# A change to a kernel

A Trainium2 kernel in Tile for eight cores. Each change is traced through the code before it is run; then its result is given, and at the end why.

## The inputs

From the reference program:

~~~python
kernel_name = 'mk_xattn_ffn_d2_seqx_r4_5add20'
~~~

The reference program's inputs, by name, type and shape, before any split over the cores:

~~~text
x: bfloat16 [4, 512, 256]
ctx_1024: bfloat16 [4, 512, 256]
L0_xattn_W_diff: bfloat16 [256, 256]
L0_xattn_b_diff: bfloat16 [256]
L0_xattn_ln_g: bfloat16 [256]
L0_xattn_ln_b: bfloat16 [256]
L0_xattn_W1: bfloat16 [1024, 256]
L0_xattn_b1: bfloat16 [1024]
L0_xattn_W2: bfloat16 [256, 1024]
L0_xattn_b2: bfloat16 [256]
L0_ffn_W_in: bfloat16 [256, 256]
L0_ffn_b_in: bfloat16 [256]
L0_ffn_W_gate: bfloat16 [256, 8]
L0_ffn_b_gate: bfloat16 [8]
L0_ffn_W1: bfloat16 [8, 256, 1024]
L0_ffn_b1: bfloat16 [8, 1024]
L0_ffn_W2: bfloat16 [8, 1024, 256]
L0_ffn_b2: bfloat16 [8, 256]
L0_ffn_W_out: bfloat16 [256, 256]
L0_ffn_b_out: bfloat16 [256]
L1_xattn_Wq: bfloat16 [256, 256]
L1_xattn_bq: bfloat16 [256]
L1_xattn_Wk: bfloat16 [256, 256]
L1_xattn_bk: bfloat16 [256]
L1_xattn_Wv: bfloat16 [256, 256]
L1_xattn_bv: bfloat16 [256]
L1_xattn_Wo: bfloat16 [256, 256]
L1_xattn_bo: bfloat16 [256]
L1_ffn_w_red: bfloat16 [256, 16]
L1_ffn_wg: bfloat16 [8, 16]
L1_ffn_W1: bfloat16 [8, 256, 512]
L1_ffn_b1: bfloat16 [8, 512]
L1_ffn_W2: bfloat16 [8, 512, 256]
L1_ffn_b2: bfloat16 [8, 256]
~~~

## The kernel

This version passes the check below. Parts that the changes do not touch are left out, as marked.

~~~python
import contextlib
import concourse.bass as bass
import concourse.tile as tile
from concourse import mybir
from concourse.masks import make_identity
ACT = mybir.ActivationFunctionType
OP = mybir.AluOpType
AX = mybir.AxisListType
F32 = mybir.dt.float32
F16 = mybir.dt.float16
BF = mybir.dt.bfloat16
P = 128
S_LIM = 75.0
def input_shard_spec():
    b = (("core_a", "core_b"), None, None)
    return {"x": b, "ctx_1024": b}
def kernel(tc, ins, outs):
    nc = tc.nc
    with (
        tc.tile_pool(name="wt", bufs=1) as wt,
        tc.tile_pool(name="act", bufs=1) as sb,
        tc.tile_pool(name="work", bufs=2) as wk,
        tc.tile_pool(name="big", bufs=4) as big,
        tc.tile_pool(name="tp", bufs=2, space=bass.MemoryType.PSUM) as tpp,
    ):
        body(nc, tc, ins, outs, wt, sb, wk, big, tpp)
def body(nc, tc, ins, outs, wt, sb, wk, big, tpp):
    pe, dve, act, pool, sp = nc.tensor, nc.vector, nc.scalar, nc.gpsimd, nc.sync
    pools = contextlib.ExitStack()
    psp = pools.enter_context(tc.tile_pool(name="ps", bufs=2, space=bass.MemoryType.PSUM))
    ppp = pools.enter_context(tc.tile_pool(name="pp", bufs=2, space=bass.MemoryType.PSUM))
    pss = pools.enter_context(tc.tile_pool(name="pss", bufs=1, space=bass.MemoryType.PSUM))
    def pp_():
        return ppp.tile([P, 512], F32, tag="pp", name="pp")
    def ps():
        return psp.tile([P, 512], F32, tag="ps", name="ps")
    def tp(dt=F16):
        return tpp.tile([P, 1024], dt, tag="tp", name="tp")
    order = contextlib.ExitStack()
    order.enter_context(tc.manual_schedule())
    half = wt.tile([P, 1], F32, name="half")
    pool.memset(half[:], 0.5)
    mhalf = wt.tile([P, 8], F32, name="mhalf")
    pool.memset(mhalf[:], -0.5)
    idf = wt.tile([P, P], F32, name="idf")
    make_identity(nc, idf[:])
    wqp = wt.tile([P, 2, 16, 32], BF, name="wqp")
    wkp = wt.tile([P, 2, 16, 32], BF, name="wkp")
    bqp = wt.tile([1, 16, 32], BF, name="bqp")
    bkp = wt.tile([1, 16, 32], BF, name="bkp")
# ... lines 51 to 53 left out
    ones = wt.tile([1, 512], F16, name="ones")
# ... lines 55 to 59 left out
    xt = sb.tile([P, 4, 256], BF, name="xt")
    ct = sb.tile([P, 4, 256], BF, name="ct")
# ... lines 62 to 64 left out
    warm = wt.tile([P, 1], F32, name="warm")
    act.activation(out=warm[:], in_=half[:], func=ACT.Tanh)
    def load_w(name, k, n, eng=sp, tag=None):
        t = wt.tile([P, k, n], BF, tag=tag or "w_" + name, name="w_" + name)
        eng.dma_start(out=t[:], in_=ins[name].rearrange("(k p) n -> p k n", p=P))
        return t
    def load_wT(name, k, n, src=None, dst=None):
        t = dst if dst is not None else wt.tile([P, k, n], BF, tag="wT_" + name, name="wT_" + name)[:]
        sp.dma_start_transpose(out=t, in_=ins[name][:, :] if src is None else src)
        return t
    row = {}
    def load_row(n, eng):
        t = wt.tile([1, 256], BF, name="row_" + n)
        eng.dma_start(out=t[:], in_=ins[n].rearrange("(o n) -> o n", o=1))
        row[n] = t[:]
    col_off = {}
    def load_cols(t, n, cnt, r, eng):
        src = ins[n]
        if len(src.shape) == 2:
            src = src.rearrange("e h -> (e h)")
        eng.dma_start(out=t[r:r + cnt, :], in_=src.rearrange("(k p) -> k p", p=P))
        col_off[n] = r
    def load_small(n, shape, src, eng=sp):
        t = wt.tile(shape, BF, name="s_" + n)
        eng.dma_start(out=t[:], in_=src)
        return t
    wdT = load_wT("L0_xattn_W_diff", 2, 256)
    ctT = sb.tile([P, 2, 512], BF, name="ctT")
# ... lines 93 to 97 left out
    bc = sb.tile([P, 3, 256], BF, name="bc")
# ... lines 99 to 101 left out
    rowsA = wt.tile([16, 128], BF, name="rowsA")
# ... lines 103 to 116 left out
    rowsB = wt.tile([96, 128], BF, name="rowsB")
# ... lines 118 to 120 left out
    for e in range(8):
        a = wt.tile([P, 2, 1024], BF, tag=f"mw1_{e}", name=f"mw1_{e}")
        sp.dma_start(out=a[:], in_=ins["L0_ffn_W1"][e].rearrange("(k p) n -> p k n", p=P))
        b = wt.tile([P, 8, 256], BF, tag=f"mw2_{e}", name=f"mw2_{e}")
# ... lines 125 to 136 left out
    id16 = wt.tile([P, P], F16, name="id16")
    dve.tensor_copy(out=id16[:], in_=idf[:])
    idb = wt.tile([P, P], BF, name="idb")
    dve.tensor_copy(out=idb[:], in_=idf[:])
    def rsqrt(out, in_, n):
        pool.tensor_tensor(out=out, in0=in_, in1=mhalf[0:in_.shape[0], 0:n], op=OP.pow)
    def ln_stats(src, n, tag, make=None):
        st = wk.tile([P, n, 6], F32, tag="st" + tag, name="st")
        mv = wk.tile([P, n, 2], F32, tag="mv" + tag, name="mv")
        ve = wk.tile([P, n], F32, tag="ve" + tag, name="ve")
        rs = wk.tile([P, n], F32, tag="rs" + tag, name="rs")
        def aggr(i):
            dve.bn_aggr(out=mv[:, i, :], in_=st[:, i, :])
            dve.tensor_scalar(out=ve[:, i:i + 1], in0=mv[:, i, 1:2], scalar1=1e-5, scalar2=None, op0=OP.add)
            rsqrt(rs[:, i:i + 1], ve[:, i:i + 1], 1)
# ... lines 152 to 158 left out
    LCLIP = -18.420680743952367
    CL = 256e-8
    TT = sb.tile([P, 2, 4, 256], F32, tag="T1", name="TT")
    TK, TQ = TT[:, 0], TT[:, 1]
    LL = sb.tile([P, 2, 4, 256], F16, tag="L8", name="LL")
    LK, LQ = LL[:, 0], LL[:, 1]
    sums = wk.tile([P, 8], F32, name="sums")
    S = wk.tile([P, 8], F32, name="S")
    lnS = wk.tile([P, 8], F32, name="lnS")
    lim = wk.tile([P, 8], F32, name="lim")
    shf = wk.tile([P, 4], F32, name="shf")
    rinv = wk.tile([P, 8], F32, name="rinv")
    ab = wk.tile([P, 2, 8], F32, name="ab")
    nmr = wk.tile([P, 4], F32, name="nmr")
    lr = sb.tile([P, 4, 256], F16, tag="lr", name="lr")
    diff = sb.tile([P, 2, 256], F16, name="diff")
    st = wk.tile([P, 4, 6], F32, name="st4")
    mv = wk.tile([P, 4, 2], F32, name="mv4")
    ve = wk.tile([P, 4], F32, name="ve4")
    rs = wk.tile([P, 4], F32, name="rs4")
    qown = sb.tile([P, 2, 256], F32, tag="ra", name="qown")
    base = sb.tile([P, 2, 256], F32, tag="rb", name="base")
    xb = sb.tile([P, 2, 256], F32, name="xb")
# ... lines 182 to 191 left out
    for q in range(2):
        w = slice(2 * q, 2 * q + 2)
        if q == 1:
            dve.reduce_sum(out=sums[:, 4:6], in_=TK[:, 0:2, :], axis=AX.X)
        dve.scalar_tensor_tensor(out=nmr[:, w], in0=mv[:, w, 0], scalar=-1.0, in1=rs[:, w], op0=OP.mult, op1=OP.mult)
        for i in (2 * q, 2 * q + 1):
            act.activation(out=TQ[:, i, :], in_=xt[:, i, :], func=ACT.Tanh, bias=nmr[:, i:i + 1], scale=rs[:, i:i + 1], accum_out=sums[:, i:i + 1])
    dve.reduce_sum(out=sums[:, 6:8], in_=TK[:, 2:4, :], axis=AX.X)
    for wsrc, wdst, bsrc, bdst in ((wk_, wkp, "L1_xattn_bk", bkp), (wq_, wqp, "L1_xattn_bq", bqp)):
        for k in range(2):
# ... lines 202 to 211 left out
    blk = wt.tile([P, P], BF, name="blk")
    pool.memset(blk[:], 0.0)
    hsel = wt.tile([P, 64], BF, name="hsel")
    pool.memset(hsel[:], 0.0)
    for j in range(4):
        pool.memset(blk[32 * j:32 * j + 32, 32 * j:32 * j + 32], 1.0)
        pool.memset(hsel[32 * j:32 * j + 32, j::20], 1.0)
    bq16 = wt.tile([1, 512], BF, name="bq16")
    pool.tensor_scalar(out=bq16[:], in0=bqpf, scalar1=0.0625, scalar2=None, op0=OP.mult)
    vA = sb.tile([P, 4, 16, 17], F16, name="vA")
    pool.memset(vA[:], 1.0)
    slot = wt.tile([P, 2, P], F16, name="slot")
    pool.iota(slot[:], pattern=[[P, 2], [1, P]], base=-512, channel_multiplier=0, allow_small_or_imprecise_dtypes=True)
    upper = wt.tile([P, P], F16, name="upper")
    pool.memset(upper[:], 1.0)
    pool.affine_select(out=upper[:], in_=upper[:], compare_op=OP.is_gt, fill=0.0, base=0, pattern=[[1, P]], channel_multiplier=-1)
    bq4 = wt.tile([4, 4, 32], BF, name="bq4")
    pool.memset(bq4[:], 0.0)
    sp.dma_start(out=bq4[:, :, 0:16], in_=ins["L1_xattn_bq"].rearrange("(g h d) -> g h d", h=4, d=16))
    blk4 = wt.tile([4, 512], F16, name="blk4")
# ... lines 232 to 234 left out
    allone = wt.tile([P, P], F16, name="allone")
    pool.memset(allone[:], 1.0)
    ecst = wt.tile([P, 16], F32, name="ecst")
    pool.memset(ecst[:], 2.718281828459045)
    vW = sb.tile([P, 4, 256], F16, name="vW")
# ... lines 240 to 243 left out
    kT = sb.tile([P, 4, 512], F16, name="kT")
    def kT_mm(g):
        p = ps()
        for d in range(2):
            pe.matmul(out=p[:], lhsT=wkpf[:, d, g * P:(g + 1) * P], rhs=ctT[:, d, :], start=(d == 0), stop=(d == 1))
        return p
# ... lines 250 to 257 left out
    for i in range(2):
        kp = wk.tile([P, 256], F32, name="kp")
        qp = wk.tile([P, 256], F32, name="qp")
# ... lines 261 to 265 left out
    for i in range(2):
        for d in range(2):
            pe.transpose(out=t[:, d * 256 + i * P:d * 256 + (i + 1) * P], in_=diff[:, i, d * P:(d + 1) * P], identity=id16[:])
    diffT = sb.tile([P, 2, 256], F16, name="diffT")
    act.copy(out=diffT[:].rearrange("p a b -> p (a b)"), in_=t[:, 0:512])
    dve.tensor_scalar(out=lim[:], in0=lnS[:], scalar1=LCLIP, scalar2=None, op0=OP.add)
    dve.tensor_tensor(out=shf[:], in0=lnS[:, 0:4], in1=lnS[:, 4:8], op=OP.subtract)
    lrT = sb.tile([P, 2, 512], F16, tag="lrT", name="lrT")
    psc = pss.tile([P, 2, 2, 256], F32, tag="pss", name="psc")
    mn = wk.tile([P, 3, 2], F32, name="mn")
    SC = 1.0 / (16.0 * 256.0)
    act.copy(out=vW[:, 0:2, :].rearrange("p a b -> p (a b)"), in_=pv2[0][:])
    for q in range(2):
# ... lines 279 to 282 left out
        for i in range(2):
            for d in range(2):
                pe.transpose(out=t[:, d * 256 + i * P:d * 256 + (i + 1) * P], in_=lr[:, 2 * q + i, d * P:(d + 1) * P], identity=id16[:])
        act.copy(out=lrT[:, :, q * 256:(q + 1) * 256], in_=t[:, 0:512].rearrange("p (d n) -> p d n", d=2))
        if q == 0:
            act.copy(out=vW[:, 2:4, :].rearrange("p a b -> p (a b)"), in_=pv2[1][:])
        if q == 1:
            dve.tensor_reduce(out=mn[:, 0, :], in_=psc[:, 0], axis=AX.X, op=OP.min)
            dve.tensor_scalar(out=mn[:, 0, :], in0=mn[:, 0, :], scalar1=SC, scalar2=None, op0=OP.mult)
        for i in range(2):
            for d in range(2):
                pe.matmul(out=psc[:, q, i, :], lhsT=diffT[:, d, i * P:(i + 1) * P], rhs=lrT[:, d, q * 256:(q + 1) * 256], start=(d == 0), stop=(d == 1))
    dve.tensor_tensor(out=base[:].rearrange("p a b -> p (a b)"), in0=pv2[0][:], in1=qown[:].rearrange("p a b -> p (a b)"), op=OP.add)
    dve.tensor_reduce(out=mn[:, 1, :], in_=psc[:, 1], axis=AX.X, op=OP.min)
    dve.scalar_tensor_tensor(out=mn[:, 2, :], in0=mn[:, 1, :], scalar=SC, in1=mn[:, 0, :], op0=OP.mult, op1=OP.min)
    pk0 = kT_mm(0)
# ... lines 299 to 303 left out
    wc0 = wt.tile([P, 2, 16], F16, name="wc0")
# ... lines 305 to 307 left out
    e0 = sb.tile([P, 2, 512], F16, tag="lr", name="e0")
    rsum = wk.tile([P, 2], F32, name="rsum")
    nri = wk.tile([P, 2], F32, name="nri")
    eT = sb.tile([P, 4, 256], F16, tag="lrT", name="eT")
    f = sb.tile([P, 2, 256], F32, tag="rc", name="f")
# ... lines 313 to 315 left out
    for i in range(2):
        for m in range(4):
            pe.transpose(out=te[i][:, m * P:(m + 1) * P], in_=e0[:, i, m * P:(m + 1) * P], identity=id16[:])
    cols = {"A": wt.tile([P, 14], F32, name="colsA"), "B": wt.tile([P, 96], F32, name="colsB")}
    dve.tensor_copy(out=eT[:, :, 0:P], in_=te[0][:, 0:512].rearrange("p (m n) -> p m n", m=4))
# ... lines 321 to 324 left out
    for i in range(2):
        for m in range(4):
            pe.matmul(out=pvs[i][:, 0:256], lhsT=eT[:, m, i * P:(i + 1) * P], rhs=vW[:, m, :], start=(m == 0), stop=(m == 3))
        if i == 0:
            t = tp(BF)
            pe.transpose(out=t[:, 0:14], in_=rowsA[0:14, :], identity=idb[0:14, 0:14])
            pe.transpose(out=t[:, 128:224], in_=rowsB[:], identity=idb[0:96, 0:96])
    pbk = tpp.tile([P, 512], F32, tag="tp", name="pbk")
    for g in range(4):
# ... lines 334 to 337 left out
    bkc = wt.tile([P, 4], F32, name="bkc")
    act.copy(out=bkc[:], in_=pbk[:, 0:4])
    def kT_ev(g, p):
        act.activation(out=kT[:, g, :], in_=p[:], func=ACT.Identity, bias=bkc[:, g:g + 1])
    kT_ev(0, pk0)
    kT_ev(1, pk1)
    hn = sb.tile([P, 2, 256], F16, name="hn")
    hT = sb.tile([P, 2, 256], F16, name="hT")
    def make_f(i):
        dve.scalar_tensor_tensor(out=f[:, i, :], in0=pvs[i][:, 0:256], scalar=nri[:, i:i + 1], in1=base[:, i, :], op0=OP.mult, op1=OP.add)
# ... lines 348 to 352 left out
    def col(n, j):
        o = col_off[n] + j
        return cols["B" if n in ("L0_ffn_b1", "L1_ffn_b1") else "A"][:, o:o + 1]
    def transpose_tok(src16, evac):
        t = tp()
        for i in range(2):
            for d in range(2):
                pe.transpose(out=t[:, d * 256 + i * P:d * 256 + (i + 1) * P], in_=src16[:, i, d * P:(d + 1) * P], identity=id16[:])
        evac(t)
    def transpose_halves(src16, evacs):
        for d in range(2):
            t = tp()
            for i in range(2):
                pe.transpose(out=t[:, i * P:(i + 1) * P], in_=src16[:, i, d * P:(d + 1) * P], identity=id16[:])
            evacs[d](t[:, 0:256])
    def normed(src, mv, rs, out):
        for i in range(2):
            dve.tensor_scalar(out=out[:, i, :], in0=src[:, i, :], scalar1=mv[:, i, 0:1], scalar2=rs[:, i:i + 1], op0=OP.subtract, op1=OP.mult)
    normed(f, mv, rs, hn)
    binb = wt.tile([P, 2], BF, name="binb")
# ... lines 373 to 380 left out
    bg = wt.tile([1, 8], F32, name="bg")
    dve.tensor_tensor(out=bg[:], in0=p[0:1, 0:8], in1=bgate[:], op=OP.add)
    bgr = wt.tile([1, 16], F16, name="bgr")
    dve.tensor_copy(out=bgr[:, 0:8], in_=bg[:])
    dve.tensor_tensor(out=bgr[:, 8:16], in0=bg[:], in1=bgr[:, 0:8], op=OP.subtract)
    mid = sb.tile([P, 8, 256], F16, tag="T1", name="mid")
    po2 = pss.tile([P, 2, 512], F32, tag="pss", name="po2")
    for i in range(2):
        pe.matmul(out=po2[:, i, 0:256], lhsT=ones[:, 0:P], rhs=row["L0_xattn_b2"], start=True, stop=False)
    def mlp_w2(k2):
        for k in (2 * k2, 2 * k2 + 1):
            for i in range(2):
                pe.matmul(out=po2[:, i, 0:256], lhsT=mid[:, k, i * P:(i + 1) * P], rhs=wx2T[:, k, :], start=False, stop=(k == 7))
    for k2 in range(4):
        p = [ps(), pp_()]
        for kk in range(2):
            k = k2 * 2 + kk
# ... lines 398 to 407 left out
    o = sb.tile([P, 2, 256], F32, tag="ra", name="o")
    def make_o(i):
        dve.tensor_tensor(out=o[:, i, :], in0=po2[:, i, 0:256], in1=f[:, i, :], op=OP.add)
    mv, rs = ln_stats(o, 2, "o", make_o)
    qq = wt.tile([P, 4, P], BF, name="qq")
    qf = sb.tile([P, 4, P], F32, tag="lr", name="qf")
# ... lines 414 to 422 left out
    for i2 in range(2):
        p = ps()
        for ii in range(2):
            i = i2 * 2 + ii
# ... lines 427 to 431 left out
    kz = wk.tile([P, 4, 512], BF, name="kz", bufs=1)
    for g in range(4):
        if g % 2 == 0:
            kf = sb.tile([P, 2, 512], BF, tag=("lr", "lrT")[g // 2], name="kf")
        p = ps() if g < 2 else pp_()
        pe.matmul(out=p[:], lhsT=qq[:, g, :], rhs=kT[:, g, :], start=True, stop=True)
        act.copy(out=kf[:, g % 2, :], in_=p[:])
        kzs.append((g, kf))
    x1 = sb.tile([P, 2, 256], F32, tag="rb", name="x1")
    for i in range(2):
        dve.scalar_tensor_tensor(out=o[:, i, :], in0=o[:, i, :], scalar=mv[:, i, 0:1], in1=bc[:, 1, :], op0=OP.subtract, op1=OP.mult)
    def make_x1(i, rs=rs):
        dve.scalar_tensor_tensor(out=x1[:, i, :], in0=o[:, i, :], scalar=rs[:, i:i + 1], in1=xb[:, i, :], op0=OP.mult, op1=OP.add)
    def logits(hiT, loT, wc, bias, lg):
        p = ps()
        for i in range(2):
            pi = p[:, i * 16:(i + 1) * 16]
            if bias is not None:
                pe.matmul(out=pi, lhsT=ones[:, 0:P], rhs=bias[:], start=True, stop=False)
            for d in range(2):
                pe.matmul(out=pi, lhsT=hiT[:, d, i * P:(i + 1) * P], rhs=wc[:, d, :], start=(bias is None and d == 0), stop=False)
            for d in range(2):
                pe.matmul(out=pi, lhsT=loT[:, d, i * P:(i + 1) * P], rhs=wc[:, d, :], start=False, stop=(d == 1))
        dve.tensor_reduce(out=lg[:], in_=p[:, 0:32].rearrange("p (i a e) -> p i e a", i=2, a=2), axis=AX.X, op=OP.add)
    mv, rs = ln_stats(x1, 2, "r0", make_x1)
    for g, kf in kzs:
        pool.tensor_tensor(out=kz[:, g, :], in0=kf[:, g % 2, :], in1=kT[:, g, :], op=OP.mult)
    hi = wk.tile([P, 2, 256], F16, tag="xhi", bufs=1, name="xhi")
    lo = wk.tile([P, 2, 256], F16, tag="xlo", bufs=1, name="xlo")
    xc = wk.tile([P, 2, 256], F32, tag="xn", bufs=1, name="xc")
    for i in range(2):
        dve.tensor_scalar(out=hi[:, i, :], in0=x1[:, i, :], scalar1=mv[:, i, 0:1], scalar2=rs[:, i:i + 1], op0=OP.subtract, op1=OP.mult)
    hiT = sb.tile([P, 2, 256], F16, name="hiT")
    loT = sb.tile([P, 2, 256], F16, name="loT")
# ... lines 466 to 469 left out
    tT = sb.tile([P, 2, 256], F16, name="tT")
# ... lines 471 to 481 left out
    psp = pools.enter_context(tc.tile_pool(name="ps1", bufs=4, space=bass.MemoryType.PSUM, reuse_waits="tile"))
    accp = pools.enter_context(tc.tile_pool(name="accp", bufs=1, space=bass.MemoryType.PSUM))
    md0 = sb.tile([P, 8, 256], F16, tag="T1", name="md0")
    def dense_w1(k2):
        p = ps()
        for kk in range(2):
            k = k2 * 2 + kk
# ... lines 489 to 497 left out
    lg = wk.tile([P, 2, 8], F32, tag="lg", name="lg")
    mx8 = wk.tile([P, 2, 8], F32, name="mx8")
    route = sb.tile([P, 2, 8], F32, name="route")
    ex = wk.tile([P, 2, 8], F32, name="ex")
    den = wk.tile([P, 2], F32, name="den")
    lgm = wk.tile([P, 2, 8], F32, name="lgm")
    msk = wk.tile([P, 2, 8], F16, name="msk")
    posx = sb.tile([P, 2, 8], F32, name="posx")
    t16 = sb.tile([P, 2, 256], F16, name="t16")
# ... lines 507 to 516 left out
    dense_w1(3)
    p = ps()
    for i in range(2):
        sl = p[:, i * 256:(i + 1) * 256]
# ... lines 521 to 523 left out
    act.copy(out=t16[:].rearrange("p a b -> p (a b)"), in_=p[:])
    p = ps()
    pe.matmul(out=p[:, 0:8], lhsT=upper[:], rhs=msk[:, 0, :], start=True, stop=True)
    pe.matmul(out=p[:, 8:16], lhsT=allone[:], rhs=msk[:, 0, :], start=True, stop=False)
# ... lines 528 to 531 left out
    def ring(shape, name, bufs, part):
        return wk.tile(shape, F16, tag=name + "2" * part, bufs=1 if part else bufs, name=name)
    def onehot(e, part=0):
        oh = ring([P, 2, P], "oh", 4, part)
        for i in range(2):
            dve.tensor_scalar(out=oh[:, i, :], in0=slot[:, part, :], scalar1=posx[:, i, e:e + 1], scalar2=None, op0=OP.is_equal)
        ohs[e] = oh
    def weigh(e, part=0):
        ohw = ring([P, 2, P], "ohw", 4, part)
        pool.tensor_tensor(out=ohw[:], in0=ohs[e][:] if e else id16[:].unsqueeze(1).to_broadcast([P, 2, P]), in1=route[:, :, e:e + 1].to_broadcast([P, 2, P]), op=OP.mult)
        ohws[e] = ohw
    def gather_x(e, part=0):
        p = ps()
        for d in range(2):
            for i in range(2):
                pe.matmul(out=p[:, d * P:(d + 1) * P], lhsT=t16[:, i, d * P:(d + 1) * P], rhs=ohs[e][:, i, :], start=(i == 0), stop=(i == 1))
        xe = ring([P, 2, P], "xe", 3, part)
        act.copy(out=xe[:].rearrange("p a b -> p (a b)"), in_=p[:, 0:256])
        xes[e] = xe
    def first(e, part=0):
        md = sb.tile([P, 8, P], F16, tag="L8", name="md") if part else big.tile([P, 8, P], F16, tag="big", name="md")
        for k4 in range(2):
            p = ps()
            for kk in range(4):
                k = k4 * 4 + kk
                for d in range(2):
                    pe.matmul(out=p[:, kk * P:(kk + 1) * P], lhsT=mw1[e][:, d, k * P:(k + 1) * P], rhs=xes[e][:, d, :], start=(d == 0), stop=(d == 1))
            for kk in range(4):
                k = k4 * 4 + kk
                b = col("L0_ffn_b1", e * 8 + k)
                if k4 == 1:
                    dve.tensor_scalar(out=md[:, k, :], in0=p[:, kk * P:(kk + 1) * P], scalar1=b, scalar2=0.0, op0=OP.add, op1=OP.max)
                else:
                    act.activation(out=md[:, k, :], in_=p[:, kk * P:(kk + 1) * P], func=ACT.Relu, bias=b)
        mdl[e] = md
    def second(e, part=0):
        p = ps()
        for k in range(8):
            pe.matmul(out=p[:, 0:256], lhsT=mdl[e][:, k, :], rhs=mw2[e][:, k, :], start=(k == 0), stop=(k == 7))
        y = ring([P, 256], "y", 3, part)
        act.copy(out=y[:], in_=p[:, 0:256])
        ys[e] = y
    def turn(e, part=0):
        if not part:
            sel[e] = ring([P, 256], "sel", 4, 0)
            sp.dma_start_transpose(out=sel[e][:].rearrange("p (i n) -> p i n", i=2), in_=ohws[e][:].rearrange("p i n -> p (i n)"))
            return
        t = tp()
        for i in range(2):
            pe.transpose(out=t[:, i * P:(i + 1) * P], in_=ohws[e][:, i, :], identity=id16[:])
        s = ring([P, 256], "sel", 3, part)
        dve.tensor_copy(out=s[:], in_=t[:, 0:256])
        sel[e] = s
    accP = [accp.tile([P, 512], F32, tag=f"accP{d}", name=f"accP{d}") for d in range(2)]
    def scatter(e, last=False):
        for d in range(2):
            pe.matmul(out=accP[d][:, 0:256], lhsT=ys[e][:, d * P:(d + 1) * P], rhs=sel[e][:], start=False, stop=last)
    onehot(1)
    onehot(2)
    y0 = wk.tile([P, 2, 256], F16, name="y0", bufs=1)
    def dense_w2(i):
        p = ps()
        for k in range(8):
            pe.matmul(out=p[:, 0:256], lhsT=md0[:, k, i * P:(i + 1) * P], rhs=mw2[0][:, k, :], start=(k == 0), stop=(k == 7))
        act.copy(out=y0[:, i, :], in_=p[:, 0:256])
    dense_w2(0)
    gather_x(1)
    dve.tensor_tensor(out=ex[:], in0=ex[:], in1=msk[:], op=OP.mult)
    dve.reduce_sum(out=den[:], in_=ex[:], axis=AX.X)
    dve.reciprocal(out=den[:], in_=den[:])
    dve.tensor_tensor(out=route[:], in0=ex[:], in1=den[:].unsqueeze(2).to_broadcast([P, 2, 8]), op=OP.mult)
    r16 = wk.tile([P, 2, 8], F16, tag="r16", name="r16")
    dve.tensor_copy(out=r16[:], in_=route[:])
    weigh(1)
    turn(1)
    weigh(0)
    cnt = wt.tile([1, 16], F32, name="cnt")
    dve.tensor_copy(out=cnt[:], in_=p[0:1, 16:32])
    dense_w2(1)
    gather_x(2)
    onehot(3)
    first(1)
    cnt8 = wt.tile([1, 8], F32, name="cnt8")
    dve.tensor_tensor(out=cnt8[:], in0=cnt[:, 0:8], in1=cnt[:, 8:16], op=OP.add)
    cmax = wt.tile([1, 1], F32, name="cmax")
    dve.reduce_max(out=cmax[:], in_=cnt8[:, 1:8], axis=AX.X)
    fits = wt.tile([1, 1], mybir.dt.int32, name="fits")
    dve.tensor_scalar(out=fits[:], in0=cmax[:], scalar1=128.5, scalar2=None, op0=OP.is_lt)
    rT = sb.tile([8, 256], F16, name="rT")
    def second_pass(es):
        kept = [dict(d) for d in (ohs, ohws, xes, mdl, ys, sel)]
        with tc.If(is_fit == 0, preferred_fallthrough_block=False):
            for e in es:
                onehot(e, 1)
                weigh(e, 1)
                gather_x(e, 1)
                first(e, 1)
                second(e, 1)
                turn(e, 1)
                scatter(e)
        for d, k in zip((ohs, ohws, xes, mdl, ys, sel), kept):
            d.update(k)
    kTz = []
    for e in range(1, 8):
        if e + 1 < 8:
            weigh(e + 1)
            turn(e + 1)
            first(e + 1)
        if e + 3 < 8:
            onehot(e + 3)
        if e + 2 < 8:
            gather_x(e + 2)
        if e == 1:
            t = tp()
            for i in range(2):
                pe.transpose(out=t[0:8, i * P:(i + 1) * P], in_=r16[:, i, :], identity=id16[:])
            dve.tensor_copy(out=rT[:], in_=t[0:8, 0:256])
        if e == 7:
            scatter(6)
            second_pass((4, 5, 6, 7))
            is_safe = nc.values_load(safe[0:1, 0:1], min_val=0, max_val=1)
        second(e)
        if e == 2:
            for d in range(2):
                pe.matmul(out=accP[d][:, 0:256], lhsT=mb2[:, d * P:(d + 1) * P], rhs=rT[:], start=True, stop=False)
                for i in range(2):
                    pe.matmul(out=accP[d][:, i * P:(i + 1) * P], lhsT=y0[:, i, d * P:(d + 1) * P], rhs=ohws[0][:, i, :], start=False, stop=False)
        if 1 < e < 7:
            scatter(e - 1)
        if e == 2:
            wgf = wt.tile([8, 16], F32, name="wgf")
            wgs = wt.tile([8, 16], F32, name="wgs")
            wss = wt.tile([8, 1], F32, name="wss")
            wrs = wt.tile([8, 1], F32, name="wrs")
            dve.tensor_tensor(out=wgs[:], in0=wg[:], in1=wg[:], op=OP.mult)
            dve.reduce_sum(out=wss[:], in_=wgs[:], axis=AX.X)
            dve.tensor_scalar(out=wss[:], in0=wss[:], scalar1=1e-8, scalar2=None, op0=OP.max)
            rsqrt(wrs[:], wss[:], 1)
            dve.tensor_scalar(out=wgf[:], in0=wg[:], scalar1=wrs[:], scalar2=None, op0=OP.mult)
        if e == 3:
            p = ps()
            pe.transpose(out=p[0:16, 0:8], in_=wgf[:], identity=idf[0:8, 0:8])
            wgT = wt.tile([16, 8], F32, name="wgT")
            dve.tensor_copy(out=wgT[:], in_=p[0:16, 0:8])
            t = tp(BF)
            for d in range(2):
                pe.transpose(out=t[0:16, d * P:(d + 1) * P], in_=wred[:, d, :], identity=idb[:])
            wredT = wt.tile([16, 2, P], F32, name="wredT")
            dve.tensor_copy(out=wredT[:].rearrange("p a b -> p (a b)"), in_=t[0:16, 0:256])
        if e == 4:
            p = ps()
            for d in range(2):
                pe.matmul(out=p[:, d * 8:d * 8 + 8], lhsT=wredT[:, d, :], rhs=wgT[:], start=True, stop=True)
            wc1 = wt.tile([P, 2, 16], F16, name="wc1")
            pv = p[:, 0:16].rearrange("p (d e) -> p d e", d=2)
            dve.tensor_copy(out=wc1[:, :, 0:8], in_=pv)
            dve.tensor_tensor(out=wc1[:, :, 8:16], in0=pv, in1=wc1[:, :, 0:8], op=OP.subtract)
        if e == 5:
            n2 = wt.tile([16, 1], F32, name="n2")
            p = ps()
            for g in range(4):
                pe.matmul(out=p[0:16, :], lhsT=hsel[:, g * 16:(g + 1) * 16], rhs=kz[:, g, :], start=(g == 0), stop=(g == 3))
            dve.reduce_max(out=n2[:], in_=p[0:16, :], axis=AX.X)
        if e == 6:
            n2m = wt.tile([1, 1], F32, name="n2m")
            p = ps()
            pe.transpose(out=p[0:1, 0:16], in_=n2[:], identity=idf[0:16, 0:16])
            dve.reduce_max(out=n2m[:], in_=p[0:1, 0:16], axis=AX.X)
            safe = wt.tile([1, 1], mybir.dt.int32, name="safe")
            dve.tensor_scalar(out=safe[:], in0=n2m[:], scalar1=S_LIM * S_LIM / 32.0, scalar2=None, op0=OP.is_lt)
        if e == 2:
            is_fit = nc.values_load(fits[0:1, 0:1], min_val=0, max_val=1)
        if e in (2, 3, 4, 5):
            j = e - 2
            if j < 2:
                kz_ = wt.tile([P, 4, 512], F16, tag=("wT_L0_xattn_W1", "wT_L0_xattn_W2")[j], name="kTz")[:]
            else:
                if j == 2:
                    kz23 = sb.tile([P, 2, 4, 512], F16, tag="T1", name="kTz")
                kz_ = kz23[:, j - 2]
            pool.memset(kz_.rearrange("p g n -> p (g n)"), 0.0)
            kTz.append(kz_)
        if e in (3, 4, 5, 6):
            j = e - 3
            dve.tensor_copy(out=kTz[j][32 * j:32 * j + 32], in_=kT[32 * j:32 * j + 32])
        if e == 4:
            second_pass((1, 2, 3))
    scatter(7, True)
    accT = sb.tile([P, 2, 2, P], F16, name="accT")
    for i in range(2):
        dve.tensor_copy(out=accT[:, i, 0, :], in_=accP[0][:, i * P:(i + 1) * P])
        act.copy(out=accT[:, i, 1, :], in_=accP[1][:, i * P:(i + 1) * P])
    nw1, nw2 = [], []
    for e in range(8):
        a = wt.tile([P, 2048], BF, tag=f"mw1_{e}", name=f"nw_{e}")
        v1 = a[:, 0:1024].rearrange("p (k n) -> p k n", k=2)
        v2 = a[:, 1024:2048].rearrange("p (k n) -> p k n", k=4)
        sp.dma_start(out=v1, in_=ins["L1_ffn_W1"][e].rearrange("(k p) n -> p k n", p=P))
        sp.dma_start(out=v2, in_=ins["L1_ffn_W2"][e].rearrange("(k p) n -> p k n", p=P))
        nw1.append(v1)
        nw2.append(v2)
    pools.close()
    psp = pools.enter_context(tc.tile_pool(name="psb", bufs=2, space=bass.MemoryType.PSUM, reuse_waits="tile"))
    wide = [contextlib.ExitStack() for _ in range(2)]
    ps2 = [wide[s].enter_context(tc.tile_pool(name=f"ps2{s}", bufs=1, side=("right", "left")[s], space=bass.MemoryType.PSUM, reuse_waits="tile")) for s in range(2)]
    turns = [0, 0]
    def tpf():
        return tpp.tile([P, 512], F32, tag="tp", name="tpf")
    def ps_pair():
        turns[0] += 1
        return ps2[(turns[0] - 1) % 2].tile([P, 2, 4, P], F32, tag="ps2", name="ps2")
    x2 = sb.tile([P, 2, 256], F32, tag="rc", name="x2")
    xa = sb.tile([P, 2, 256], F16, name="xa")
    xaT = sb.tile([P, 2, 2, P], F16, name="xaT")
    qT = sb.tile([P, 2, 4, P], F16, name="qT")
    stt = sb.tile([P, 2, 4, 6], F32, name="stt")
    mvv = sb.tile([P, 2, 4, 2], F32, name="mvv")
    vee = sb.tile([P, 2, 4], F32, name="vee")
    rss = sb.tile([P, 2, 4], F32, name="rss")
    def stats1(src, i, s):
        dve.bn_stats(out=stt[:, i, s, :], in_=src)
        dve.bn_aggr(out=mvv[:, i, s, :], in_=stt[:, i, s, :])
        dve.tensor_scalar(out=vee[:, i, s:s + 1], in0=mvv[:, i, s, 1:2], scalar1=1e-5, scalar2=None, op0=OP.add)
        rsqrt(rss[:, i, s:s + 1], vee[:, i, s:s + 1], 1)
        return mvv[:, i, s, 0:1], rss[:, i, s:s + 1]
    def tr1(src, dst):
        t = tp()
        for d in range(2):
            pe.transpose(out=t[:, d * P:(d + 1) * P], in_=src[:, d * P:(d + 1) * P], identity=id16[:])
        dve.tensor_copy(out=dst.rearrange("p d n -> p (d n)"), in_=t[:, 0:256])
    def fold_max(i):
        with tc.If(is_safe == 0, preferred_fallthrough_block=False):
            nm = sb.tile([P, 16, 32], F16, tag="nm", name="nm")
            pool.memset(nm[:], 0.0)
            mx = sb.tile([P, 16], F32, tag="mx", name="mx")
            p = ps()
            for h in range(16):
                g, j = h // 4, h % 4
                pe.matmul(out=p[:], lhsT=qT[32 * j:32 * j + 32, i, g, :], rhs=kT[32 * j:32 * j + 32, g, :], start=True, stop=True)
                dve.reduce_max(out=mx[:, h:h + 1], in_=p[:], axis=AX.X)
            dve.tensor_scalar(out=nm[:, :, 16], in0=mx[:], scalar1=-1.0, scalar2=None, op0=OP.mult)
            t = tp()
            for g in range(4):
                pe.transpose(out=t[:, g * P:(g + 1) * P], in_=nm[:, g * 4:g * 4 + 4, :].rearrange("p h d -> p (h d)"), identity=id16[:])
            dve.tensor_tensor(out=qT[:, i].rearrange("p g n -> p (g n)"), in0=qT[:, i].rearrange("p g n -> p (g n)"), in1=t[:, 0:512], op=OP.add)
    def scores(i, u):
        g, j0 = u // 2, (u % 2) * 2
        p = ps_pair()
        for k in range(4):
            for jj in range(2):
                j = j0 + jj
                pe.matmul(out=p[:, jj, k, :], lhsT=kTz[j][:, g, k * P:(k + 1) * P], rhs=qT[:, i, g, :], start=True, stop=True)
        pt = big.tile([P, 2, 4, P], BF, tag="big", name="pt")
        act.activation(out=pt[:].rearrange("p j k n -> p (j k n)"), in_=p[:].rearrange("p j k n -> p (j k n)"), func=ACT.Exp, scale=0.25)
        return pt
    def pv(i, u, pt, po):
        for jj in range(2):
            h = (u // 2) * 4 + (u % 2) * 2 + jj
            for k in range(4):
                pe.matmul(out=po[:, h * 17:(h + 1) * 17], lhsT=pt[:, jj, k, :], rhs=vA[:, k, h, :], start=(k == 0), stop=(k == 3))
    rden = sb.tile([P, 2, 16], F32, name="rden")
    cx16 = sb.tile([P, 2, 256], F16, name="cx16")
    cxT = sb.tile([P, 2, 2, P], F16, name="cxT")
    x3 = sb.tile([P, 2, 256], F32, name="x3")
    hi1 = sb.tile([P, 2, 256], F16, name="hi1")
    lo1 = sb.tile([P, 2, 256], F16, name="lo1")
    xc1 = sb.tile([P, 2, 256], F32, tag="rb", name="xc1")
    hT1 = sb.tile([P, 2, 2, P], F16, name="hT1")
    lT1 = sb.tile([P, 2, 2, P], F16, name="lT1")
    lg1 = sb.tile([P, 2, 8], F32, name="lg1")
    gate = sb.tile([P, 2, 8], F32, name="gate")
    gT = sb.tile([8, 2, P], F16, name="gT")
    sm1 = sb.tile([P, 2, 40], F32, name="sm1")
    g16 = sb.tile([P, 2, 8], F16, name="g16")
    acc1 = sb.tile([P, 2, 256], F32, tag="ra", name="acc1")
    def post_chain(i, po):
        pov = po[:, 0:272].rearrange("p (h d) -> p h d", d=17)
        dve.reciprocal(out=rden[:, i, :], in_=pov[:, :, 16])
        dve.tensor_tensor(out=cx16[:, i, :].rearrange("p (h d) -> p h d", d=16), in0=pov[:, :, 0:16], in1=rden[:, i, :].unsqueeze(2).to_broadcast([P, 16, 16]), op=OP.mult)
        yield 0.9
        tr1(cx16[:, i, :], cxT[:, i])
        yield 0.8
        p = tpf()
        pe.matmul(out=p[:, 0:256], lhsT=ones[:, 0:P], rhs=row["L1_xattn_bo"], start=True, stop=False)
        for d in range(2):
            pe.matmul(out=p[:, 0:256], lhsT=cxT[:, i, d, :], rhs=wo_[:, d, :], start=False, stop=(d == 1))
# ... lines 818 to 829 left out
        for src in (hT1, lT1):
            for d in range(2):
                pe.matmul(out=p[:, 0:16], lhsT=src[:, i, d, :], rhs=wc1[:, d, :], start=(n == 0), stop=(n == 3))
                n += 1
        dve.tensor_reduce(out=lg1[:, i, :], in_=p[:, 0:16].rearrange("p (a e) -> p e a", a=2), axis=AX.X, op=OP.add)
        mx, lm, ex1, sm = sm1[:, i, 0:8], sm1[:, i, 8:16], sm1[:, i, 16:24], sm1[:, i, 24:25]
        dve.reduce_max(out=mx[:, 0:1], in_=lg1[:, i, :], axis=AX.X)
        dve.tensor_scalar(out=lm, in0=lg1[:, i, :], scalar1=mx[:, 0:1], scalar2=None, op0=OP.subtract)
        pool.tensor_tensor(out=ex1, in0=ecst[:, 0:8], in1=lm, op=OP.pow)
        yield 2.5
        dve.reduce_sum(out=sm, in_=ex1, axis=AX.X)
        dve.reciprocal(out=sm, in_=sm)
        dve.tensor_scalar(out=gate[:, i, :], in0=lm, scalar1=0.0, scalar2=sm, op0=OP.is_ge, op1=OP.mult)
        dve.tensor_copy(out=g16[:, i, :], in_=gate[:, i, :])
    gbc = sb.tile([P, 2, P], F16, name="gbc")
    mdw = sb.tile([P, 2, 4, P], F16, tag="lrT", name="mdw")
    def weigh_last(ee):
        dve.tensor_tensor(out=mdw[:, ee], in0=md[7][:, ee], in1=gbc[:, ee:ee + 1, :].to_broadcast([P, 4, P]), op=OP.mult)
    def b2_t(i):
        t = tp()
        pe.transpose(out=t[0:8, 0:P], in_=g16[:, i, :], identity=id16[:])
        if i == 1:
            for ee in range(2):
                pe.transpose(out=t[:, (1 + ee) * P:(2 + ee) * P], in_=g16[:, 1, 6 + ee:7 + ee].to_broadcast([P, P]), identity=id16[:])
        dve.tensor_copy(out=gT[:, i, :], in_=t[0:8, 0:P])
        if i == 1:
            dve.tensor_copy(out=gbc[:].rearrange("p e n -> p (e n)"), in_=t[:, P:3 * P])
    def b2_mm(i):
        p = tpf()
        pe.matmul(out=p[:, 0:256], lhsT=gT[:, i, :], rhs=nb2[:], start=True, stop=True)
        dve.tensor_tensor(out=acc1[:, i, :], in0=p[:, 0:256], in1=acc1[:, i, :], op=OP.add)
    mine = [sb.tile([P, 256], BF, name=f"mine{i}") for i in range(2)]
    def moe1_w1(i, pr, tick):
        p = [w1p[1 - pr % 2].tile([P, 4, P], F32, tag="w1p", name="w1p") for _ in range(2)]
        md = big.tile([P, 2, 4, P], F16, tag="big", name="md1")
        for ee in (1, 0):
            e = 2 * pr + ee
            for k in range(4):
                for d in range(2):
                    pe.matmul(out=p[ee][:, k, :], lhsT=nw1[e][:, d, k * P:(k + 1) * P], rhs=hT1[:, i, d, :], start=(d == 0), stop=(d == 1))
                if ee == 0:
                    tick(0.262)
            if ee and pr % 2 == 0:
                xh = wk.tile([P, 4, P], F16, tag="xh", name="xh")
                o = col_off["L1_ffn_b1"] + (2 * pr + 1) * 4
                dve.tensor_tensor(out=xh[:], in0=p[1][:], in1=cols["B"][:, o:o + 4].unsqueeze(2).to_broadcast([P, 4, P]), op=OP.add)
        for ee in (1, 0) if pr % 2 else (0,):
            for k in range(4):
                act.activation(out=md[:, ee, k, :], in_=p[ee][:, k, :], func=ACT.Gelu, bias=col("L1_ffn_b1", (2 * pr + ee) * 4 + k))
        if pr % 2 == 0:
            act.activation(out=md[:, 1].rearrange("p k n -> p (k n)"), in_=xh[:].rearrange("p k n -> p (k n)"), func=ACT.Gelu)
        return md
    def moe1_w2(i, pr, md, tick):
        if (i, pr) == (1, 3):
            p = w1p[1].tile([P, 512], F32, tag="w1p", name="w2p")[:, 0:256]
            for ee in (1, 0):
                for k in range(4):
                    pe.matmul(out=p, lhsT=mdw[:, ee, k, :], rhs=nw2[6 + ee][:, k, :], start=(ee == 1 and k == 0), stop=(ee == 0 and k == 3))
            return p
        p = ps()
        parts = [p[:, 0:256], p[:, 256:512]]
        for ee in range(2):
            for k in range(4):
                pe.matmul(out=parts[ee], lhsT=md[:, ee, k, :], rhs=nw2[2 * pr + ee][:, k, :], start=(k == 0), stop=(k == 3))
                tick(0.131)
        return parts
    def moe1_acc(i, pr, p):
        if (i, pr) == (1, 3):
            dve.tensor_tensor(out=mine[1][:], in0=p, in1=acc1[:, 1, :], op=OP.add)
            return
        for ee in range(2):
            e = 2 * pr + ee
            dst = mine[i][:] if e == 7 else acc1[:, i, :]
            dve.scalar_tensor_tensor(out=dst, in0=p[ee], scalar=gate[:, i, e:e + 1], in1=x3[:, i, :] if e == 0 else acc1[:, i, :], op0=OP.mult, op1=OP.add)
    class Chain:
        def __init__(self, gen):
            self.gen, self.t, self.due, self.done, self.steps = gen, 0.0, 0.0, False, 0
            self.step()
        def step(self):
            self.steps += 1
            try:
                self.due = self.t + next(self.gen)
            except StopIteration:
                self.done = True
        def tick(self, dt):
            self.t += dt
            if not self.done and self.t >= self.due:
                self.step()
        def until(self, steps):
            while self.steps < steps and not self.done:
                self.step()
        def finish(self):
            while not self.done:
                self.step()
    pq = ps_pair()
    pxs = [ps()[:, 0:256] for i in range(2)]
    for i in range(2):
        pe.matmul(out=pxs[i], lhsT=ones[:, 0:P], rhs=row["L0_ffn_b_out"], start=True, stop=False)
    for i in range(2):
        for d in range(2):
            pe.matmul(out=pxs[i], lhsT=accT[:, i, d, :], rhs=wout[:, d, :], start=False, stop=(d == 1))
    def q_bias(out):
        pe.matmul(out=out, lhsT=bq4[:].rearrange("g h d -> g (h d)"), rhs=blk4[:], start=True, stop=False)
    def q_mm(out, i, g):
        for d in range(2):
            pe.matmul(out=out[:, g * P:(g + 1) * P], lhsT=wqpf[:, d, g * P:(g + 1) * P], rhs=xaT[:, i, d, :], start=False, stop=(g == 3 and d == 1))
    pq0 = pq[:, 0].rearrange("p g n -> p (g n)")
    pq1 = tpf()
    q_bias(pq0)
    q_bias(pq1[:])
    def make_x2(i):
        dve.tensor_tensor(out=x2[:, i, :], in0=pxs[i], in1=x1[:, i, :], op=OP.add)
    mr = [None, None]
    t = tp()
    tx = [t[:, 0:256], t[:, 256:512]]
    def normed_T(i):
        dve.tensor_scalar(out=xa[:, i, :], in0=x2[:, i, :], scalar1=mr[i][0], scalar2=mr[i][1], op0=OP.subtract, op1=OP.mult)
        for d in range(2):
            pe.transpose(out=tx[i][:, d * P:(d + 1) * P], in_=xa[:, i, d * P:(d + 1) * P], identity=id16[:])
        (dve.tensor_copy if i else act.copy)(out=xaT[:, i].rearrange("p d n -> p (d n)"), in_=tx[i])
    make_x2(0)
    mr[0] = stats1(x2[:, 0, :], 0, 0)
    make_x2(1)
    dve.bn_stats(out=stt[:, 1, 0, :], in_=x2[:, 1, :])
    normed_T(0)
    dve.bn_aggr(out=mvv[:, 1, 0, :], in_=stt[:, 1, 0, :])
    dve.tensor_scalar(out=vee[:, 1, 0:1], in0=mvv[:, 1, 0, 1:2], scalar1=1e-5, scalar2=None, op0=OP.add)
    rsqrt(rss[:, 1, 0:1], vee[:, 1, 0:1], 1)
    mr[1] = mvv[:, 1, 0, 0:1], rss[:, 1, 0:1]
    for g in range(4):
        q_mm(pq0, 0, g)
    act.copy(out=qT[:, 0].rearrange("p g n -> p (g n)"), in_=pq0)
    normed_T(1)
    fold_max(0)
    q_mm(pq1, 1, 0)
    units = [(i, u) for i in range(2) for u in range(8)]
    po = [ps(), None]
    pts = {}
    def issue(n):
        if n < len(units):
            i, u = units[n]
            if (i, u) == (1, 0):
                fold_max(1)
            pts[n] = scores(i, u)
    of = outs[0].rearrange("b n d -> (b n) d").rearrange("(r i p) d -> i p r d", p=P, i=2)
    def gather(src, dst, n, tag):
        every = sb.tile([P, 8, n], BF, tag=tag, name="every")
        with tc.collective(replica_groups=[list(range(8))], shared_outs=[every[:]], sems=1) as cc:
            (recv,) = cc.sems
            cc.remote_dma_broadcast_einops(every[:], src[:], remote_sem=recv, repeat="R p f -> S p R f")
            cc.wait_inc(recv, 16, acquire=[every[:]])
        sp.dma_start(out=dst, in_=every[:])
    def tick(dt):
        for c in chs:
            c.tick(dt)
    md, pw = {}, {}
    LEAD = 3
    def w1(n):
        if n < 8:
            chs[n // 4].until(4)
            md[n] = moe1_w1(n // 4, n % 4, tick)
    def accumulate(n):
        chs[n // 4].finish()
        moe1_acc(n // 4, n % 4, pw.pop(n))
    issue(0)
    issue(1)
    for g in range(1, 4):
        q_mm(pq1, 1, g)
    dve.tensor_copy(out=qT[:, 1].rearrange("p g n -> p (g n)"), in_=pq1[:])
    chs = []
    for n, (i, u) in enumerate(units[:-1]):
        issue(n + 2)
        if (i, u) == (1, 0):
            po[1] = ps()
            chs.append(Chain(post_chain(0, po[0])))
        pv(i, u, pts.pop(n), po[i])
        if i == 1 and chs[0].steps < 5:
            chs[0].tick(0.95)
    w1p = [None, None]
    def to_w1p(s):
        wide[s].close()
        w1p[s] = pools.enter_context(tc.tile_pool(name=f"w1p{s}", bufs=2, side=("right", "left")[s], space=bass.MemoryType.PSUM, reuse_waits="tile"))
    to_w1p(1)
    w1(0)
    to_w1p(0)
    pv(1, 7, pts.pop(15), po[1])
    chs.append(Chain(post_chain(1, po[1])))
    for n in range(1, LEAD):
        w1(n)
    for n in range(8):
        i, pr = n // 4, n % 4
        if n == 2:
            accumulate(1)
        if n == 3:
            b2_mm(0)
        pw[n] = moe1_w2(i, pr, md.pop(n), tick)
        if pr and n not in (2, 5):
            accumulate(n - 1)
        if n == 1:
            b2_t(0)
        if n == 4:
            chs[1].finish()
            b2_t(1)
        w1(n + LEAD)
        if n == 4:
            accumulate(4)
            b2_mm(1)
        if n in (5, 6):
            weigh_last(1 if n == 5 else 0)
        if pr == 3:
            accumulate(n)
            gather(mine[i], of[i], 256, ("L8", "T1")[i])
    order.close()
    pools.close()
~~~

## The check

Each version is built for the chip and then run in the instruction-level simulator with its race detector on. The run must end, and the outputs must be finite and agree with the reference within bounds. A version can fail by a data race, a semaphore race, a deadlock, NaN or inf, wrong values, a read of memory that it has not written, or a refusal by the build. The simulator fills memory that was never written with NaN and refuses most reads of bytes that still belong to an earlier tile. Tile gives a tile its slot at its first write; tiles of one tag take their slots in the order in which the code first writes them, while other ready work may be reordered; a deadlock over slots is found when the kernel is built.

## Change 1, to the kernel above

~~~diff
--- before.py
+++ after.py
@@ -649,7 +649,6 @@
         if e == 7:
             scatter(6)
             second_pass((4, 5, 6, 7))
-            is_safe = nc.values_load(safe[0:1, 0:1], min_val=0, max_val=1)
         second(e)
         if e == 2:
             for d in range(2):
@@ -686,19 +685,6 @@
             pv = p[:, 0:16].rearrange("p (d e) -> p d e", d=2)
             dve.tensor_copy(out=wc1[:, :, 0:8], in_=pv)
             dve.tensor_tensor(out=wc1[:, :, 8:16], in0=pv, in1=wc1[:, :, 0:8], op=OP.subtract)
-        if e == 5:
-            n2 = wt.tile([16, 1], F32, name="n2")
-            p = ps()
-            for g in range(4):
-                pe.matmul(out=p[0:16, :], lhsT=hsel[:, g * 16:(g + 1) * 16], rhs=kz[:, g, :], start=(g == 0), stop=(g == 3))
-            dve.reduce_max(out=n2[:], in_=p[0:16, :], axis=AX.X)
-        if e == 6:
-            n2m = wt.tile([1, 1], F32, name="n2m")
-            p = ps()
-            pe.transpose(out=p[0:1, 0:16], in_=n2[:], identity=idf[0:16, 0:16])
-            dve.reduce_max(out=n2m[:], in_=p[0:1, 0:16], axis=AX.X)
-            safe = wt.tile([1, 1], mybir.dt.int32, name="safe")
-            dve.tensor_scalar(out=safe[:], in0=n2m[:], scalar1=S_LIM * S_LIM / 32.0, scalar2=None, op0=OP.is_lt)
         if e == 2:
             is_fit = nc.values_load(fits[0:1, 0:1], min_val=0, max_val=1)
         if e in (2, 3, 4, 5):
@@ -716,11 +702,16 @@
             dve.tensor_copy(out=kTz[j][32 * j:32 * j + 32], in_=kT[32 * j:32 * j + 32])
         if e == 4:
             second_pass((1, 2, 3))
+    pn2 = ps()
+    for g in range(4):
+        pe.matmul(out=pn2[0:16, :], lhsT=hsel[:, g * 16:(g + 1) * 16], rhs=kz[:, g, :], start=(g == 0), stop=(g == 3))
     scatter(7, True)
     accT = sb.tile([P, 2, 2, P], F16, name="accT")
     for i in range(2):
         dve.tensor_copy(out=accT[:, i, 0, :], in_=accP[0][:, i * P:(i + 1) * P])
         act.copy(out=accT[:, i, 1, :], in_=accP[1][:, i * P:(i + 1) * P])
+    n2 = wt.tile([16, 1], F32, name="n2")
+    dve.reduce_max(out=n2[:], in_=pn2[0:16, :], axis=AX.X)
     nw1, nw2 = [], []
     for e in range(8):
         a = wt.tile([P, 2048], BF, tag=f"mw1_{e}", name=f"nw_{e}")
@@ -935,6 +926,8 @@
             pe.matmul(out=out[:, g * P:(g + 1) * P], lhsT=wqpf[:, d, g * P:(g + 1) * P], rhs=xaT[:, i, d, :], start=False, stop=(g == 3 and d == 1))
     pq0 = pq[:, 0].rearrange("p g n -> p (g n)")
     pq1 = tpf()
+    n2t = pq[0:1, 1, 0, 0:16]
+    pe.transpose(out=n2t, in_=n2[:], identity=idf[0:16, 0:16])
     q_bias(pq0)
     q_bias(pq1[:])
     def make_x2(i):
@@ -950,8 +943,13 @@
     make_x2(0)
     mr[0] = stats1(x2[:, 0, :], 0, 0)
     make_x2(1)
+    n2m = wt.tile([1, 1], F32, name="n2m")
+    dve.reduce_max(out=n2m[:], in_=n2t, axis=AX.X)
+    safe = wt.tile([1, 1], mybir.dt.int32, name="safe")
+    dve.tensor_scalar(out=safe[:], in0=n2m[:], scalar1=S_LIM * S_LIM / 32.0, scalar2=None, op0=OP.is_lt)
+    normed_T(0)
+    is_safe = nc.values_load(safe[0:1, 0:1], min_val=0, max_val=1)
     dve.bn_stats(out=stt[:, 1, 0, :], in_=x2[:, 1, :])
-    normed_T(0)
     dve.bn_aggr(out=mvv[:, 1, 0, :], in_=stt[:, 1, 0, :])
     dve.tensor_scalar(out=vee[:, 1, 0:1], in0=mvv[:, 1, 0, 1:2], scalar1=1e-5, scalar2=None, op0=OP.add)
     rsqrt(rss[:, 1, 0:1], vee[:, 1, 0:1], 1)
@@ -959,9 +957,8 @@
     for g in range(4):
         q_mm(pq0, 0, g)
     act.copy(out=qT[:, 0].rearrange("p g n -> p (g n)"), in_=pq0)
+    fold_max(0)
     normed_T(1)
-    fold_max(0)
-    q_mm(pq1, 1, 0)
     units = [(i, u) for i in range(2) for u in range(8)]
     po = [ps(), None]
     pts = {}
@@ -993,7 +990,7 @@
         moe1_acc(n // 4, n % 4, pw.pop(n))
     issue(0)
     issue(1)
-    for g in range(1, 4):
+    for g in range(4):
         q_mm(pq1, 1, g)
     dve.tensor_copy(out=qT[:, 1].rearrange("p g n -> p (g n)"), in_=pq1[:])
     chs = []
~~~

### Trace

1. The diff, hunk by hunk.
   - The first hunk removes the `is_safe` load at e == 7.
   - The second removes the e == 5 and e == 6 blocks: four `hsel`/`kz` matmuls into a `ps` tile, `n2`, a transpose into another `ps` tile, `n2m` and `safe`.
   - The third adds `pn2 = ps()` with those four matmuls before `scatter(7, True)`, and `n2` after the `accT` copies.
   - The fourth adds `n2t = pq[0:1, 1, 0, 0:16]` and a transpose into it, before `q_bias`.
   - The fifth adds `n2m` and `safe` after `make_x2(1)`, moves `normed_T(0)` ahead of `bn_stats` for half 1, and puts the `is_safe` load between them.
   - The sixth places `fold_max(0)` before `normed_T(1)` and drops the early `q_mm(pq1, 1, 0)`.
   - The seventh widens the late loop to `range(4)`. Pool tags in play: `ps`, `ps2`, and tag `tp` of `tpp`.

2. Are `n2`, `n2m` and `safe` written before they are read? `n2` is written by `dve.reduce_max(out=n2[:], in_=pn2[0:16, :])` and first read by the transpose after `pq1 = tpf()`. `n2m` comes from `n2t`, `safe` from `n2m`, and the load of `safe` follows. `is_safe` is used only in `fold_max`, first called after the load. The chain is complete.

3. Is `kz` intact at its later read? It has its own tag in `wk` with `bufs=1`, written once per g for g = 0..3. The printed lines put no other tile on that tag, and `hsel` is a `wt` tile with its own name. The late matmuls read the same bytes as before.

4. Does `pn2` fit? At that point `ps` is the `ps1` pool with `bufs=4`. With two `accp` tiles and two `tp` tiles that is 4 + 2 + 2 = 8 banks, as before. `pn2[0:16, :]` is 512 fp32, one bank. Its group is start at g = 0, stop at g = 3. `scatter(7, True)` writes the `accP` banks, not this one. The VectorE read is printed before `pools.close()`, and the later pools use `reuse_waits="tile"`. Nothing overlaps.

5. Is the new operand `n2t` legal, and can its bank collide? `pq` is `[P, 2, 4, P]` F32, 4096 bytes per partition: `pq[:, 0]` fills one 2 KiB bank and `pq[:, 1]` the next. The transpose is fp32 in and out, `[16, 1]` to `[1, 16]`, at partition 0. `q_bias(pq0)` has `start=True`, and by the Trainium skill's PSUM page it clears bits only in the bank that contains its output, so bank 1 keeps its data. VectorE reads bank 1 while TensorE may write bank 0; these are different banks. `n2t` is one tensor input from PSUM. This access closes.

6. Does the `pq` slot come back? `turns` gives `pq` pool `ps2[0]`, `issue(0)` pool `ps2[1]`, `issue(1)` pool `ps2[0]`. The last readers of `pq` are the `n2t` reduce and `act.copy(out=qT[:, 0]..., in_=pq0)`, both issued before `issue(1)`. It closes.

7. Can the `is_safe` load stall in a cycle? TensorE's queue has the `n2` transpose, the biases and the two transposes of `normed_T(0)` before it. VectorE computes `safe` before its own `normed_T(0)` work. No writer of `safe` lies behind the load. There is no cycle here.

8. Does moving `normed_T(0)` ahead of `bn_stats` for half 1 hurt? It reads `mr[0]`, set by `stats1(x2[:, 0, :], 0, 0)`, and writes `xa[:, 0]` and `xaT[:, 0]`. The half-1 statistics touch `stt[:, 1, 0]`, `mvv[:, 1, 0]`, `vee[:, 1, 0:1]`. They are disjoint.

9. Which tiles hold tag `tp` when `fold_max(0)` is reached? `tpp` has `bufs=2`. First, `pq1 = tpf()` is `[P, 512]` F32, first written by `q_bias(pq1[:])`. Second, `t = tp()` carries `tx = [t[:, 0:256], t[:, 256:512]]`, first written by the transposes of `normed_T(0)` into `tx[0]`. Both slots are taken.

10. When is each freed in the old order? `normed_T(1)` wrote `tx[1]` and its `dve.tensor_copy` read it, the last access of `t`. `fold_max(0)` came next, and its own `t = tp()` could take that slot. `pq1` stayed live, since `q_mm(pq1, 1, g)` and `dve.tensor_copy(out=qT[:, 1]..., in_=pq1[:])` follow.

11. And in the new order? The lines are `act.copy(... in_=pq0)`, `fold_max(0)`, `normed_T(1)`. Inside `fold_max(0)`, after 16 score matmuls, `t = tp()` is first written by `pe.transpose(out=t[:, g * P:(g + 1) * P], ...)` at g = 0. It is the third live tile of the tag. Slot of `pq1`: its four `q_mm` groups, g = 0..3, and its evacuation come after `issue(0)` and `issue(1)`, all later. Slot of `tx`: `pe.transpose(out=tx[1]..., in_=xa[:, 1, ...])` and its copy are in `normed_T(1)`, also later. Neither tile has had its last access.

12. Could the scheduler lift the later work ahead? The code is under `order.enter_context(tc.manual_schedule())`, closed only at the end, so issue follows the written order. The `tc.If` body is also one discrete unit, not interleaved with outside instructions. TensorE would have to finish the transpose at g = 0 in the branch before it reaches the transposes into `tx[1]`, while that branch transpose waits for their release. Rarely taking the branch does not help, since slots are assigned at build time whatever the value of `is_safe`.

13. Could the `ps()` in `fold_max(0)` be short as well? `psb` has `bufs=2`, held by `pxs[0]` and `pxs[1]`, both last read in `make_x2`. Those are before it, so that one is free. Only the `tp` tag is short.

14. Is the seventh hunk sound by itself? `q_bias` opens the group in `pq1`, then g = 0..3 all accumulate, with stop at g == 3 and d == 1. `xaT[:, 1]` is written by `normed_T(1)` before. The values would be right, but this hunk also leaves `pq1` open across `fold_max(0)`, as it already was.

15. Weighing: the moved `n2` reduction, the borrowed half of `pq` and the register load all hold. The third `tp` tile in `fold_max(0)` needs a slot whose two holders are both released only by instructions behind it. That cycle is fixed by the written order, independent of data and timing, so it should be met at build, before any simulation. The forecast is a deadlock over the slots of tag `tp`.

Verdict before the run: it deadlocks (chance of passing: 4 in 100).

### Result

The version deadlocked.

~~~text
concourse.bass_interp.DeadlockException: Deadlock detected!
Tile tp_1812 (needed by I-1774, BassTileConditionalBlock from kernel.py::754) is waiting for a slot of tag 'tp' (without tag= or offset=, a tile's tag is its name) of pool 'tp' (bufs=2); all of that tag's slots are held by tp_1732, tpf_1728.
If the tiles on a line above must be live at the same time, raise bufs= for their tag or give some of them another tag.
Core 0, ins I-1818, InstTensorScalarPtr from kernel.py::939 deadlocked waiting for instruction I-1774, BassTileConditionalBlock from kernel.py::754 to start in instruction I-1818
Core 0, ins I-1819, InstMatmult from kernel.py::941 deadlocked waiting for instruction I-1818, InstTensorScalarPtr from kernel.py::939 to complete in instruction I-1819
Core 0, ins I-1819, InstMatmult from kernel.py::941 deadlocked waiting for instruction I-1774, BassTileConditionalBlock from kernel.py::754 to start in instruction I-1819
Core 0, ins I-1820, InstMatmult from kernel.py::941 deadlocked waiting for instruction I-1818, InstTensorScalarPtr from kernel.py::939 to complete in instruction I-1820
Core 0, ins I-1820, InstMatmult from kernel.py::941 deadlocked waiting for instruction I-1819, InstMatmult from kernel.py::941 to start in instruction I-1820
Core 0, ins I-1821, InstTensorCopy from kernel.py::942 deadlocked waiting for instruction I-1820, InstMatmult from kernel.py::941 to complete in instruction I-1821
Core 0, ins I-1821, InstTensorCopy from kernel.py::942 deadlocked waiting for instruction I-1819, InstMatmult from kernel.py::941 to complete in instruction I-1821
Core 0, ins I-1821, InstTensorCopy from kernel.py::942 deadlocked waiting for instruction I-1818, InstTensorScalarPtr from kernel.py::939 to start in instruction I-1821
Core 0, ins I-1824, InstMatmult from kernel.py::774 deadlocked waiting for instruction I-1817, InstTensorTensor from kernel.py::767 to complete in instruction I-1824
Core 0, ins I-1824, InstMatmult from kernels/tile_own_e14f03067e
~~~

## Trying a fix

Step 11 found it: the block I-1774 is `fold_max(0)`, tp_1812 its `t`, tpf_1728 `pq1`, and tp_1732 the shared `t`. I-1818 to I-1821, `normed_T(1)`, wait behind it. One `tp` tile per half frees the first before `fold_max(0)` and keeps the new order.

~~~diff
--- before.py
+++ after.py
@@ -934,11 +934,10 @@
         dve.tensor_tensor(out=x2[:, i, :], in0=pxs[i], in1=x1[:, i, :], op=OP.add)
     mr = [None, None]
-    t = tp()
-    tx = [t[:, 0:256], t[:, 256:512]]
     def normed_T(i):
+        t = tp()
         dve.tensor_scalar(out=xa[:, i, :], in0=x2[:, i, :], scalar1=mr[i][0], scalar2=mr[i][1], op0=OP.subtract, op1=OP.mult)
         for d in range(2):
-            pe.transpose(out=tx[i][:, d * P:(d + 1) * P], in_=xa[:, i, d * P:(d + 1) * P], identity=id16[:])
-        (dve.tensor_copy if i else act.copy)(out=xaT[:, i].rearrange("p d n -> p (d n)"), in_=tx[i])
+            pe.transpose(out=t[:, d * P:(d + 1) * P], in_=xa[:, i, d * P:(d + 1) * P], identity=id16[:])
+        (dve.tensor_copy if i else act.copy)(out=xaT[:, i].rearrange("p d n -> p (d n)"), in_=t[:, 0:256])
     make_x2(0)
     mr[0] = stats1(x2[:, 0, :], 0, 0)
~~~

`pq1` keeps one slot. The other passes from the half-0 tile, last read by the `act.copy` before `fold_max(0)`, to the branch tile and then to the half-1 tile. At most two are live, and no PSUM is added. `fold_max(1)` comes after `pq1` is evacuated. The remaining risk is a fault of the moved `n2` chain or register load hidden by the build deadlock; their operands and order recount cleanly. Chance of passing: 88 in 100.

The patched version passed the check.

The pass confirms that one `tp` tile per half breaks the slot cycle and that no second fault of the check lay behind it; the patched version was not run on a chip. The patch cures the fault and keeps every part of the change. It gives up the shared tile: half 1's transposes now write a tile of their own and must wait for a slot. `fold_max(1)` needs no mending, since `pq1` is copied out before it.

## Why change 1 failed

The deciding rule is the count in the code: tag `tp` has `bufs=2`, a slot comes back only after its tile's last access, and `tc.manual_schedule()` fixes the order of those accesses. Before the change, `normed_T(1)` made the last access of the shared `t` ahead of `fold_max(0)`. That order protected the lines, although `pq1` stayed open across the branch there too.

On a chip. The build stops while the instructions are being ordered, so no program exists and nothing reaches a chip.

The trace in hindsight. Steps 9 to 12 decided it, and they hold: two holders of tag `tp`, a third tile inside the branch, and both last accesses behind the branch. Step 12's point that slots are assigned at build time is why a rarely taken branch did not help.

The patched version keeps all parts of the change, the early `fold_max(0)` included. The doubts closed in steps 2 to 8, 13 and 14 (the moved `n2` reduction, the borrowed half of `pq`, the register load, the wider late loop) are therefore settled for the check as a whole, though no run tested one alone. The bank sum of step 4 assumes that the older PSUM pools `ps`, `pp` and `pss` are closed in left-out lines before `ps1` opens; steps 9 to 12 use printed lines. The trace named no second fault, and none showed.

To carry over. When a block that allocates one tile of a tag, even inside a rarely taken `tc.If`, is moved under a manual schedule of every engine, as here, list the tiles of that tag that hold slots at the new place and check that the block can get a slot: one must be unused, or the last access of its holder must come ahead of the block. The same check is due when a holder's last access is moved behind such a block. A tile shared by two steps holds its slot until the later step has read it.
